# A change to a kernel

A Trainium2 kernel in Tile. Each change is traced through the code before it is run; then its result is given, and at the end why.

## The kernel

This version passes the check below.

~~~python
from collections import deque
from contextlib import ExitStack
import concourse.bass as bass
import concourse.tile as tile
from concourse import mybir
from concourse.masks import make_identity, make_upper_triangular
from concourse._compat import with_exitstack
F32 = mybir.dt.float32
I32 = mybir.dt.int32
AF = mybir.ActivationFunctionType
ALU = mybir.AluOpType
AX = mybir.AxisListType
PSUM = bass.MemoryType.PSUM
P = 128
AHEAD = 2
TS = 16
SC = 4
NS = 2
NH = 4
WINDOWS = (8, 7)
@with_exitstack
def kernel_body(
    ctx: ExitStack,
    tc: tile.TileContext,
    x: bass.AP,
    h0: bass.AP,
    w_ih: bass.AP,
    w_hh: bass.AP,
    b_ih: bass.AP,
    b_hh: bass.AP,
    w_gate: bass.AP,
    w_gate_up: bass.AP,
    w_down: bass.AP,
    w_sh_gate_up: bass.AP,
    w_sh_down: bass.AP,
    out: bass.AP,
):
    nc = tc.nc
    B, T, D = x.shape
    G3 = w_ih.shape[1]
    E = w_gate.shape[1]
    IM = w_down.shape[1]
    ISH = w_sh_down.shape[0]
    NQ = D // P
    NB = T // TS
    NSH = ISH // IM
    NF = IM // P
    assert B * TS == P and D == 512 and G3 == 3 * D and IM == 256 and ISH % IM == 0
    ends = [sum(WINDOWS[: w + 1]) for w in range(len(WINDOWS))]
    assert ends[-1] < NB
    WT = max(WINDOWS) * P
    NT = (2 * WT - E) // P + E
    NM = WT // P
    n_tiles = [(2 * w * P - E) // P + E for w in WINDOWS]
    def window_of(k):
        return next((w for w, e in enumerate(ends) if k < e), None)
    const = ctx.enter_context(tc.tile_pool(name="const", bufs=1))
    wts = ctx.enter_context(tc.tile_pool(name="wts", bufs=1))
    up_pool = ctx.enter_context(tc.tile_pool(name="up", bufs=3))
    down_pool = ctx.enter_context(tc.tile_pool(name="down", bufs=4))
    xpool = ctx.enter_context(tc.tile_pool(name="xpool", bufs=4))
    one = ctx.enter_context(tc.tile_pool(name="one", bufs=1))
    state = ctx.enter_context(tc.tile_pool(name="state", bufs=1))
    two = ctx.enter_context(tc.tile_pool(name="two", bufs=2))
    three = ctx.enter_context(tc.tile_pool(name="three", bufs=2))
    kept = ctx.enter_context(tc.tile_pool(name="kept", bufs=2 * max(WINDOWS) + 2))
    dram = ctx.enter_context(tc.tile_pool(name="dram", bufs=1, space=bass.MemoryType.DRAM))
    ps_gru = ctx.enter_context(tc.tile_pool(name="ps_gru", bufs=1, space=PSUM))
    ps_mm = ctx.enter_context(tc.tile_pool(name="ps_mm", bufs=3, space=PSUM))
    ps_t = ctx.enter_context(tc.tile_pool(name="ps_t", bufs=2, space=PSUM))
    ps_o = ctx.enter_context(tc.tile_pool(name="ps_o", bufs=1, space=PSUM))
    ctx.enter_context(tc.manual_schedule())
    x_tiles = {}
    def load_x(k, queue=nc.sync):
        xt = xpool.tile([P, D], F32, tag="x", name=f"x_{k}")
        queue.dma_start(xt, x[:, k * TS : (k + 1) * TS, :])
        x_tiles[k] = xt
    load_x(0, nc.scalar)
    wih = wts.tile([P, NQ, G3], F32, name="wih")
    for g in range(3):
        nc.sync.dma_start(
            wih[:, :, g * D : (g + 1) * D],
            w_ih[:, g * D : (g + 1) * D].rearrange("(q p) n -> p q n", p=P),
        )
    bias = const.tile([P, G3], F32, name="bias")
    nc.gpsimd.dma_start(bias, b_ih.partition_broadcast(P))
    bias_h = up_pool.tile([P, 2 * D], F32, tag="wu", name="bias_h")
    nc.gpsimd.dma_start(bias_h, b_hh[0 : 2 * D].partition_broadcast(P))
    h = state.tile([P, NQ, 32], F32, name="h")
    nc.vector.memset(h, 0.0)
    h0v = h0.rearrange("b (q j i) -> b j q i", q=NQ, j=4)
    for j in range(4):
        nc.gpsimd.dma_start(h[32 * j : 32 * j + B], h0v[:, j])
    whh = wts.tile([P, NQ, G3], F32, name="whh")
    for q in range(NQ):
        nc.sync.dma_start(whh[:, q, :], w_hh[q * P : (q + 1) * P, :])
    load_x(1)
    wg = wts.tile([P, NQ, E], F32, name="wg")
    wsu = [wts.tile([P, NQ, 2, IM], F32, name=f"wsu_{c}") for c in range(NSH)]
    wsd = [wts.tile([P, NF, D], F32, name=f"wsd_{c}") for c in range(NSH)]
    def load_shared():
        nc.sync.dma_start(wg, w_gate.rearrange("(q p) e -> p q e", p=P))
        up = w_sh_gate_up.rearrange("(q p) (two c f) -> p q two c f", p=P, two=2, f=IM)
        down = w_sh_down.rearrange("(c f p) n -> c p f n", p=P, f=NF)
        for c in range(NSH):
            for two_i in range(2):
                nc.sync.dma_start(wsu[c][:, :, two_i, :], up[:, :, two_i, c, :])
            nc.sync.dma_start(wsd[c], down[c])
    ident = const.tile([P, P], F32, name="ident")
    make_identity(nc, ident)
    seeds = [const.tile([P, SC, 2 * P], F32, name=f"seeds_{i}") for i in range(NS)]
    seeds_n = const.tile([P, SC, P], F32, name="seeds_n")
    seed_hn = const.tile([P, P], F32, name="seed_hn")
    states = [const.tile([P, NQ, 32], F32, name=f"hT_{i}") for i in range(NH)]
    for st in [*seeds, seeds_n, seed_hn, *states]:
        nc.vector.memset(st, 0.0)
    tri = const.tile([P, P], F32, name="tri")
    make_upper_triangular(nc, tri, val=1.0, diag=False)
    ones = const.tile([P, P], F32, name="ones")
    nc.gpsimd.memset(ones, 1.0)
    before = const.tile([P, E, E], F32, name="before")
    upto = const.tile([P, E, E], F32, name="upto")
    nc.gpsimd.memset(before, 0.0)
    nc.gpsimd.memset(upto, 0.0)
    for e in range(E):
        if e:
            nc.gpsimd.memset(before[:, e, 0:e], 1.0)
        nc.gpsimd.memset(upto[:, e, 0 : e + 1], 1.0)
    def counting(name, step, n, channel=0, pool=const):
        i = pool.tile([P, n], I32, tag="wd" if pool is down_pool else f"{name}_i", name=f"{name}_i")
        nc.gpsimd.iota(i, [[step, n]], base=0, channel_multiplier=channel)
        f = pool.tile([P, n], F32, tag="wd" if pool is down_pool else name, name=name)
        nc.vector.tensor_copy(f, i)
        return f
    part = counting("part", 0, 1, channel=1)
    first_place = counting("first_place", WT, E)
    full = counting("full", P, NM)
    entry = const.tile([P, 2, 2], F32, name="entry")
    vacant = up_pool.tile([P, P, 2], F32, tag="wu", name="vacant")
    along = counting("along", 1, P, pool=down_pool)
    nc.vector.memset(vacant[:, :, 0], 0.0)
    nc.vector.tensor_scalar(vacant[:, :, 1], along, 2.0 * WT, None, ALU.add)
    for i in range(2):
        nc.vector.tensor_scalar(entry[:, i, 0:1], part, 1.0, None, ALU.add)
        nc.vector.tensor_scalar(entry[:, i, 1:2], part, float(i * WT), None, ALU.add)
    gi = const.tile([P, 4, 3, P], F32, name="gi")
    gi_dram = [dram.tile([P, 4, 3 * P], F32, name=f"gid_{i}") for i in range(2)]
    nc.vector.tensor_tensor(
        bias[:, 0 : 2 * D], bias[:, 0 : 2 * D], bias_h, ALU.add
    )
    b_hn = b_hh[2 * D : G3].rearrange("(q j i) -> j q i", q=NQ, j=4)
    for j in range(4):
        nc.gpsimd.dma_start(
            seed_hn[32 * j : 32 * j + B].rearrange("p (q i) -> p q i", i=32),
            b_hn[j].partition_broadcast(B),
        )
    windows = range(len(WINDOWS))
    rows = [dram.tile([1 + n * P, D], F32, name=f"rows_{w}") for w, n in enumerate(WINDOWS)]
    results = [dram.tile([2 * WT + P, D], F32, name=f"results_{w}") for w in windows]
    lists = [dram.tile([E * NM + 1, P, 2], F32, name=f"list_{w}") for w in windows]
    none = up_pool.tile([1, D], F32, tag="wu", name="none")
    nc.gpsimd.memset(none, 0.0)
    for w in windows:
        nc.gpsimd.dma_start(rows[w][0:1, :], none)
        nc.gpsimd.dma_start(lists[w][:, :, :], vacant[0 : E * NM + 1])
    ps_rz = ps_gru.tile([P, 2 * P], F32, name="ps_rz")
    ps_n = ps_gru.tile([P, P], F32, name="ps_n")
    for ps in (ps_rz, ps_n):
        n = ps.shape[-1]
        nc.tensor.matmul(ps, seeds[0][:, 0, 0:P], seeds[0][:, 0, 0:n], start=True, stop=True)
    xT_of = {}
    def transpose_x(k):
        ps = ps_t.tile([P, NQ, P], F32, tag="tp", name=f"xTp_{k}")
        for q in range(NQ):
            nc.tensor.transpose(ps[:, q, :], x_tiles[k][:, q * P : (q + 1) * P], ident)
        xT = two.tile([P, NQ, P], F32, tag="xT", name=f"xT_{k}", bufs=1)
        nc.scalar.copy(xT, ps)
        xT_of[k] = xT
    def project(k, g):
        box = {}
        def piece(q):
            if q == 0:
                box["ps"] = ps_mm.tile([P, D], F32, tag="mm", name=f"gip_{k}_{g}")
            ps = box["ps"]
            nc.tensor.matmul(
                ps,
                xT_of[k][:, q, :],
                wih[:, q, g * D : (g + 1) * D],
                start=(q == 0),
                stop=(q == NQ - 1),
            )
            if q < NQ - 1:
                return
            nc.vector.tensor_tensor(
                gi[:, :, g, :].rearrange("p j (q i) -> p j q i", i=32),
                ps.rearrange("p (q j i) -> p j q i", j=4, i=32),
                bias[:, g * D : (g + 1) * D].rearrange("p (q j i) -> p j q i", j=4, i=32),
                ALU.add,
            )
            if g == 2:
                nc.sync.dma_start(
                    gi_dram[k % 2].rearrange("p j n -> p (j n)"),
                    gi.rearrange("p j a n -> p (j a n)"),
                )
                projected.add(k)
        return [(MM, lambda q=q: piece(q)) for q in range(NQ)]
    projected = set()
    def load_seeds(c):
        k, o = divmod(c * SC, TS)
        assert k in projected
        src = gi_dram[k % 2].rearrange("(b t) j n -> b j t n", t=TS)
        for j in range(4):
            to = slice(32 * j, 32 * j + B)
            nc.sync.dma_start(seeds_n[to], src[:, j, o : o + SC, 2 * P : 3 * P])
            nc.sync.dma_start(seeds[c % NS][to], src[:, j, o : o + SC, 0 : 2 * P])
        turned = two.tile([P, SC, NQ, 32], F32, tag="nT", name=f"nT_{c}")
        nT_of[c] = turned
    def turn_seeds(c):
        nc.vector.transpose(
            nT_of[c].rearrange("p t q b -> p (t q b)"), seeds_n.rearrange("p t a -> p (t a)")
        )
    nT_of = {}
    def open_gates(n, part):
        c, t = divmod(n, SC)
        if part == 0:
            nc.scalar.copy(ps_rz, seeds[c % NS][:, t, 0 : 2 * P])
        else:
            nc.scalar.copy(ps_n, seed_hn)
    whh_v = whh.rearrange("p q (a j i) -> p q a j i", j=4, i=32)
    hc_of = {}
    def step(n):
        k, t = divmod(n, TS)
        c, ts = divmod(n, SC)
        hT, new = states[n % NH], states[(n + 1) % NH][:, :, 0:B]
        for ps, lo, hi in ((ps_rz, 0, 2 * NQ), (ps_n, 2 * NQ, 3 * NQ)):
            for q in range(NQ):
                for j in range(4):
                    nc.tensor.matmul(
                        ps[32 * j : 32 * (j + 1), :].rearrange("p (a i) -> p a i", i=32),
                        hT[:, q, :],
                        whh_v[:, q, lo:hi, j, :],
                        start=False,
                        stop=(q == NQ - 1),
                        skip_group_check=True,
                    )
        gT = state.tile([P, 2 * NQ, 32], F32, tag="gT", name=f"gT_{n}")
        nc.vector.transpose(gT.rearrange("p a b -> p (a b)"), ps_rz)
        rz = state.tile([P, 2 * NQ, B], F32, tag="rz", name=f"rz_{n}")
        nc.scalar.activation(rz, gT[:, :, 0:B], AF.Sigmoid)
        if n + 1 < T:
            open_gates(n + 1, 0)
        gn = state.tile([P, NQ, 32], F32, tag="gn", name=f"gn_{n}")
        nc.vector.transpose(gn.rearrange("p a b -> p (a b)"), ps_n)
        nt = state.tile([P, NQ, B], F32, tag="nt", name=f"nt_{n}")
        nc.vector.tensor_tensor(nt, gn[:, :, 0:B], rz[:, 0:NQ, :], ALU.mult)
        nc.vector.tensor_tensor(nt, nT_of[c][:, ts, :, 0:B], nt, ALU.add)
        nn = state.tile([P, NQ, B], F32, tag="nn", name=f"nn_{n}")
        nc.scalar.activation(nn, nt, AF.Tanh)
        if n + 1 < T:
            open_gates(n + 1, 1)
        omz = state.tile([P, NQ, B], F32, tag="omz", name=f"omz_{n}")
        nc.vector.tensor_scalar(omz, rz[:, NQ:, :], -1.0, 1.0, ALU.mult, ALU.add)
        zh = state.tile([P, NQ, B], F32, tag="zh", name=f"zh_{n}")
        nc.vector.tensor_tensor(zh, rz[:, NQ:, :], hT[:, :, 0:B], ALU.mult)
        nc.vector.tensor_tensor(nn, omz, nn, ALU.mult)
        nc.vector.tensor_tensor(new, nn, zh, ALU.add)
        if t == 0:
            hc_of[k] = two.tile([P, NQ, P], F32, tag="hc", name=f"hc_{k}")
        nc.gpsimd.tensor_copy(
            hc_of[k].rearrange("p q (b t) -> p q b t", t=TS)[:, :, :, t], new
        )
    MM, TR = 0.86, 0.12
    lg_of, rank_of, chosen, weight_of, comb_of = {}, {}, {}, {}, {}
    places_of, count_of = {}, {}
    def choose(k):
        hc = hc_of[k]
        ps = ps_mm.tile([P, E], F32, tag="mm", name=f"lgp_{k}")
        for q in range(NQ):
            nc.tensor.matmul(ps, hc[:, q, :], wg[:, q, :], start=(q == 0), stop=(q == NQ - 1))
        lg = two.tile([P, E], F32, tag="lg", name=f"lg_{k}")
        nc.scalar.copy(lg, ps)
        lg_of[k] = lg
    def order_experts(k):
        lg = lg_of[k]
        of_j = lg.unsqueeze(1).broadcast_to([P, E, E])
        of_e = lg.unsqueeze(2).broadcast_to([P, E, E])
        gt = two.tile([P, E, E], F32, tag="gt", name=f"gt_{k}", bufs=1)
        eq = two.tile([P, E, E], F32, tag="eq", name=f"eq_{k}", bufs=1)
        nc.vector.tensor_tensor(gt, of_j, of_e, ALU.is_gt)
        nc.vector.tensor_tensor(eq, of_j, of_e, ALU.is_equal)
        nc.vector.tensor_tensor(eq, eq, before, ALU.mult)
        nc.vector.tensor_tensor(gt, gt, eq, ALU.add)
        rank = two.tile([P, E], F32, tag="rank", name=f"rank_{k}")
        nc.vector.tensor_reduce(rank, gt, AX.X, ALU.add)
        rank_of[k] = rank
    def weigh(k):
        lg, rank = lg_of.pop(k), rank_of.pop(k)
        ch = two.tile([P, 2, E], F32, tag="ch", name=f"ch_{k}")
        for i in range(2):
            nc.vector.tensor_scalar(ch[:, i, :], rank, float(i), None, ALU.is_equal)
        chosen[k] = ch
        gap8 = two.tile([P, E], F32, tag="gap8", name=f"gap8_{k}")
        nc.vector.tensor_tensor(gap8, ch[:, 0, :], ch[:, 1, :], ALU.subtract)
        nc.vector.tensor_tensor(gap8, gap8, lg, ALU.mult)
        gap = two.tile([P, 1], F32, tag="gap", name=f"gap_{k}")
        nc.vector.tensor_reduce(gap, gap8, AX.X, ALU.add)
        w2 = kept.tile([P, 2], F32, tag="w2", name=f"w2_{k}")
        nc.scalar.activation(w2[:, 0:1], gap, AF.Sigmoid)
        nc.scalar.activation(w2[:, 1:2], gap, AF.Sigmoid, scale=-1.0)
        weight_of[k] = w2
    def combine_weights(k):
        ch, w2 = chosen.pop(k), weight_of.pop(k)
        comb = two.tile([P, E], F32, tag="comb", name=f"comb_{k}", bufs=1)
        nc.vector.tensor_scalar(comb, ch[:, 0, :], w2[:, 0:1], None, ALU.mult)
        nc.vector.scalar_tensor_tensor(comb, ch[:, 1, :], w2[:, 1:2], comb, ALU.mult, ALU.add)
        comb_of[k] = comb
    def give_places(k):
        w = window_of(k)
        ch = chosen.pop(k)
        any_ = two.tile([P, E], F32, tag="any", name=f"any_{k}")
        nc.vector.tensor_tensor(any_, ch[:, 0, :], ch[:, 1, :], ALU.add)
        new = w not in count_of
        if new:
            count_of[w] = two.tile([P, E], F32, tag="count", name=f"count_{w}")
        ps = ps_mm.tile([P, E], F32, tag="mm", name=f"posp_{k}")
        nc.tensor.matmul(ps, tri, any_, start=True, stop=new)
        if not new:
            nc.tensor.matmul(ps, ones, count_of[w], start=False, stop=True)
        place = two.tile([P, E], F32, tag="place", name=f"place_{k}")
        nc.vector.tensor_tensor(place, ps, first_place, ALU.add)
        nc.vector.tensor_tensor(ch, ch, place.unsqueeze(1).broadcast_to([P, 2, E]), ALU.mult)
        plf = two.tile([P, 2], F32, tag="plf", name=f"plf_{k}")
        nc.vector.tensor_reduce(plf, ch, AX.X, ALU.add)
        pl = two.tile([P, 2], I32, tag="pl", name=f"pl_{k}")
        nc.vector.tensor_copy(pl, plf)
        said = two.tile([P, 2, 2], F32, tag="said", name=f"said_{k}")
        nc.vector.tensor_scalar(said, entry, float(first_token(k)), None, ALU.add)
        places_of[k] = pl, said
        if new:
            nc.vector.tensor_copy(count_of[w], any_)
        else:
            nc.vector.tensor_tensor(count_of[w], count_of[w], any_, ALU.add)
    def first_token(k):
        w = window_of(k)
        return (k - ends[w] + WINDOWS[w]) * P
    def send_rows(k):
        w, f = window_of(k), first_token(k)
        hc = hc_of[k]
        pl, said = places_of.pop(k)
        for i in range(2):
            nc.gpsimd.indirect_dma_start(
                out=lists[w].rearrange("r p v -> (r p) v"),
                out_offset=bass.IndirectOffsetOnAxis(ap=pl[:, i : i + 1], axis=0),
                in_=said[:, i, :],
                in_offset=None,
            )
        ps = ps_t.tile([P, D], F32, tag="tp", name=f"hrp_{k}")
        for q in range(NQ):
            nc.tensor.transpose(ps[:, q * P : (q + 1) * P], hc[:, q, :], ident)
        hr = two.tile([P, D], F32, tag="y", name=f"hr_{k}")
        nc.scalar.copy(hr, ps)
        nc.sync.dma_start(rows[w][1 + f : 1 + f + P, :], hr)
    steer_of, rows_of, laid = {}, {}, {}
    def small(shape, tag, w, dtype=F32, bufs=1):
        return two.tile([P, *shape], dtype, tag=tag, name=f"{tag}_{w}", bufs=bufs)
    def lay_tiles(w, part_no):
        if part_no == 0:
            ps = ps_mm.tile([P, E], F32, tag="mm", name=f"cntp_{w}")
            nc.tensor.matmul(ps, ones, count_of[w], start=True, stop=True)
            cnt = small([E], "cnt", w)
            nc.vector.tensor_copy(cnt, ps)
            laid["cnt"] = cnt
        elif part_no == 1:
            cnt = laid["cnt"]
            more = small([E, NM], "more", w)
            nc.vector.tensor_tensor(
                more,
                cnt.unsqueeze(2).broadcast_to([P, E, NM]),
                full.unsqueeze(1).broadcast_to([P, E, NM]),
                ALU.is_gt,
            )
            nt = small([E], "nte", w)
            nc.vector.tensor_reduce(nt, more, AX.X, ALU.add)
            ee = small([E, E], "ee", w)
            nc.vector.tensor_tensor(ee, upto, nt.unsqueeze(1).broadcast_to([P, E, E]), ALU.mult)
            cum = small([E], "cum", w)
            nc.vector.tensor_reduce(cum, ee, AX.X, ALU.add)
            laid.update(nt=nt, cum=cum)
        elif part_no == 2:
            past = small([E], "past", w)
            nc.vector.tensor_scalar(past, laid["cum"], part, None, ALU.is_le)
            ex = small([1], "ex", w)
            nc.vector.tensor_reduce(ex, past, AX.X, ALU.add)
            nc.vector.tensor_tensor(past, past, laid["nt"], ALU.mult)
            no = small([1], "no", w)
            nc.vector.tensor_reduce(no, past, AX.X, ALU.add)
            nc.vector.tensor_tensor(no, part, no, ALU.subtract)
            nc.vector.scalar_tensor_tensor(no, ex, float(NM), no, ALU.mult, ALU.add)
            at = small([1], "at", w, I32)
            nc.vector.tensor_scalar(at, no, float(E * NM), None, ALU.min)
            got = small([P, 2], "listed", w)
            nc.gpsimd.indirect_dma_start(
                out=got.rearrange("i p v -> i (p v)"),
                out_offset=None,
                in_=lists[w].rearrange("r p v -> r (p v)"),
                in_offset=bass.IndirectOffsetOnAxis(ap=at, axis=0),
            )
            laid.update(ex=ex, got=got)
        elif part_no == 3:
            spread = small([NT], "spread", w)
            nc.vector.tensor_scalar(
                spread, ident[:, 0:NT], laid["ex"], None, ALU.mult
            )
            ps = ps_mm.tile([P, NT], F32, tag="mm", name=f"exp_{w}")
            nc.tensor.matmul(ps, ones, spread, start=True, stop=True)
            steer = small([NT], "steer", w, I32, bufs=2)
            nc.vector.tensor_scalar(steer, ps, float(E - 1), None, ALU.min)
            steer_of[w] = steer
        else:
            ps = ps_t.tile([P, 2, P], F32, tag="tp", name=f"listp_{w}")
            for v in range(2):
                nc.tensor.transpose(ps[:, v, :], laid["got"][:, :, v], ident)
            ix = small([2, NT], "ix", w, I32, bufs=2)
            nc.vector.tensor_copy(ix, ps[:, :, 0:NT])
            rows_of[w] = ix
            laid.clear()
    po_of = {}
    def gated(ps, act, weight=None):
        nc.scalar.activation(act, ps[:, 0:IM], AF.Sigmoid)
        if weight is None:
            nc.vector.tensor_tensor(act, ps[:, 0:IM], act, ALU.mult)
        else:
            nc.vector.scalar_tensor_tensor(act, ps[:, 0:IM], weight, act, ALU.mult, ALU.mult)
        nc.vector.tensor_tensor(act, ps[:, IM : 2 * IM], act, ALU.mult)
    def unit(name, box, lhs, w_up, w_down_, weight, done, before_=None):
        def up(q):
            if q == 0:
                box["ps"] = ps_mm.tile([P, 2 * IM], F32, tag="mm", name=f"gu_{name}")
            nc.tensor.matmul(box["ps"], lhs(q), w_up(q), start=(q == 0), stop=(q == NQ - 1))
            if q == NQ - 1:
                act = three.tile([P, IM], F32, tag="act", name=f"act_{name}")
                gated(box["ps"], act, weight and weight())
                box["act"] = act
        def turn():
            ps = ps_t.tile([P, NF, P], F32, tag="tp", name=f"actTp_{name}")
            for f in range(NF):
                nc.tensor.transpose(ps[:, f, :], box["act"][:, f * P : (f + 1) * P], ident)
            actT = two.tile([P, NF, P], F32, tag="actT", name=f"actT_{name}")
            nc.scalar.copy(actT, ps)
            box["actT"] = actT
        def down(f):
            done(f, box["actT"][:, f, :], w_down_(f))
        return (
            [(NQ * TR, before_)] if before_ else [],
            [(MM, lambda q=q: up(q)) for q in range(NQ)],
            [(NF * TR, turn)],
            [(MM, lambda f=f: down(f)) for f in range(NF)],
        )
    def into_block(k, order, n):
        def done(f, lhs, rhs):
            if order == 0 and f == 0:
                po_of[k] = ps_o.tile([P, D], F32, tag="po", name=f"po_{k}")
            last = order == n - 1 and f == NF - 1
            nc.tensor.matmul(po_of[k], lhs, rhs, start=(order == 0 and f == 0), stop=last)
            if last:
                xt = x_tiles.pop(k)
                nc.vector.tensor_tensor(xt, po_of.pop(k), xt, ALU.add)
                if window_of(k) is None:
                    store(k, xt)
                else:
                    sum_dram[k] = dram.tile([P, D], F32, name=f"sum_{k}")
                    nc.sync.dma_start(sum_dram[k][:, :], xt)
        return done
    sum_dram = {}
    def store(k, xt):
        nc.sync.dma_start(out[:, k * TS : (k + 1) * TS, :], xt)
    def shared_unit(k, c, n):
        return unit(
            f"s{c}_{k}",
            {},
            lambda q: hc_of[k][:, q, :],
            lambda q: wsu[c][:, q].rearrange("p two f -> p (two f)"),
            lambda f: wsd[c][:, f, :],
            None,
            into_block(k, c, n),
        )
    def dense_unit(k, e, n):
        box = {}
        def fetch():
            box["wu"] = up_pool.tile([P, NQ, 2 * IM], F32, tag="wu", name=f"wue_{e}")
            box["wd"] = down_pool.tile([P, NF, D], F32, tag="wd", name=f"wde_{e}")
            nc.sync.dma_start(box["wu"], w_gate_up[e].rearrange("(q p) n -> p q n", p=P))
            nc.sync.dma_start(box["wd"], w_down[e].rearrange("(f p) n -> p f n", p=P))
        fetches.append((box, fetch))
        return unit(
            f"e{e}_{k}",
            box,
            lambda q: hc_of[k][:, q, :],
            lambda q: box["wu"][:, q, :],
            lambda f: box["wd"][:, f, :],
            lambda: comb_of[k][:, e : e + 1],
            into_block(k, NSH + e, n),
            before_=lambda: next_fetch(box),
        )
    fetches = deque()
    def next_fetch(box=None):
        if box is not None:
            assert fetches[0][0] is box, "order of units"
            fetches.popleft()
        for n, (b, f) in enumerate(list(fetches)[:AHEAD]):
            if "wu" not in b:
                f()
            if n == 0 and "rows" in b:
                b.pop("rows")()
    def tile_unit(w, i):
        box = {}
        def fetch_rows():
            box["xr"] = two.tile([P, D], F32, tag="xr", name=f"xr_{w}_{i}")
            nc.gpsimd.indirect_dma_start(
                out=box["xr"],
                out_offset=None,
                in_=rows[w][:, :],
                in_offset=bass.IndirectOffsetOnAxis(ap=rows_of[w][:, 0, i : i + 1], axis=0),
            )
        box["rows"] = fetch_rows
        def fetch():
            box["wu"] = up_pool.tile([P, NQ, 2 * IM], F32, tag="wu", name=f"wut_{w}_{i}")
            box["wd"] = down_pool.tile([P, NF, D], F32, tag="wd", name=f"wdt_{w}_{i}")
            e = nc.values_load(
                steer_of[w][0:1, i : i + 1],
                engines=(mybir.EngineType.SP,),
                min_val=0,
                max_val=E - 1,
            )
            nc.sync.dma_start(
                box["wu"],
                w_gate_up[bass.ds(e, 1)].rearrange("o (q p) n -> p (o q) n", p=P),
            )
            nc.sync.dma_start(
                box["wd"],
                w_down[bass.ds(e, 1)].rearrange("o (f p) n -> p (o f) n", p=P),
            )
        def before_():
            ps = ps_t.tile([P, NQ, P], F32, tag="tp", name=f"xrTp_{w}_{i}")
            for q in range(NQ):
                nc.tensor.transpose(ps[:, q, :], box["xr"][:, q * P : (q + 1) * P], ident)
            xrT = one.tile([P, NQ, P], F32, tag="xrT", name=f"xrT_{w}_{i}")
            nc.scalar.copy(xrT, ps)
            box["xrT"] = xrT
            next_fetch(box)
        def done(f, lhs, rhs):
            if f == 0:
                box["y"] = ps_mm.tile([P, D], F32, tag="mm", name=f"yp_{w}_{i}")
            nc.tensor.matmul(box["y"], lhs, rhs, start=(f == 0), stop=(f == NF - 1))
            if f == NF - 1:
                y = two.tile([P, D], F32, tag="y", name=f"y_{w}_{i}")
                nc.vector.tensor_copy(y, box["y"])
                nc.gpsimd.indirect_dma_start(
                    out=results[w][:, :],
                    out_offset=bass.IndirectOffsetOnAxis(
                        ap=rows_of[w][:, 1, i : i + 1], axis=0
                    ),
                    in_=y,
                    in_offset=None,
                )
        fetches.append((box, fetch))
        return unit(
            f"t{i}_{w}",
            box,
            lambda q: box["xrT"][:, q, :],
            lambda q: box["wu"][:, q, :],
            lambda f: box["wd"][:, f, :],
            None,
            done,
            before_=before_,
        )
    def collect(k):
        box = {}
        def gather():
            box["x"] = two.tile([P, D], F32, tag="sum", name=f"sumx_{k}", bufs=1)
            nc.sync.dma_start(box["x"], sum_dram[k][:, :])
            w, f = window_of(k), first_token(k)
            for i in range(2):
                box[i] = one.tile([P, D], F32, tag=f"got{i}", name=f"got{i}_{k}")
                nc.sync.dma_start(box[i], results[w][i * WT + f : i * WT + f + P, :])
        def add():
            xt, w2 = box["x"], weight_of.pop(k)
            for i in range(2):
                nc.vector.scalar_tensor_tensor(
                    xt, box[i], w2[:, i : i + 1], xt, ALU.mult, ALU.add
                )
            store(k, xt)
        return gather, add
    queue = deque()
    pipe = []
    def feed(stages):
        for u in list(pipe):
            queue.extend(u.pop(0))
            if not u:
                pipe.remove(u)
        if stages is not None:
            before_, up, turn, down = stages
            queue.extend(before_)
            queue.extend(up)
            pipe.append([turn, down])
    FIRST = object()
    def fill():
        while queue:
            queue.popleft()[1]()
    later = deque()
    def then(work):
        queue.append((0.0, work))
    transpose_x(0)
    for g in range(3):
        for _, work in project(0, g):
            work()
    nc.vector.transpose(states[0].rearrange("p q b -> p (q b)"), h.rearrange("p q i -> p (q i)"))
    for c in range(NS):
        load_seeds(c)
        if c == 0:
            turn_seeds(0)
    for part_no in range(2):
        open_gates(0, part_no)
    load_shared()
    tiles = deque()
    for k in range(NB):
        at = {}
        if k + 1 < NB:
            at[0] = [lambda k=k: transpose_x(k + 1)]
        if k > 0:
            at.setdefault(0, []).append(lambda k=k: choose(k - 1))
            for s, f in enumerate((order_experts, weigh, give_places, send_rows)):
                at[s + 1] = [lambda f=f, k=k: f(k - 1)]
        opens = k in ends
        if opens:
            w = ends.index(k)
            for s in range(5):
                at[s + 4] = at.get(s + 4, []) + [lambda w=w, s=s: lay_tiles(w, s)]
            at[9] = [next_fetch]
            last = k + (WINDOWS[w + 1] if w + 1 < len(WINDOWS) else 1)
            assert not tiles
            tiles.extend(tile_unit(w, i) for i in range(n_tiles[w]))
            dense = [dense_unit(NB - 1, e, NSH + E) for e in range(E)] if last == NB else []
        n_now = -(-len(tiles) // (last - k)) if tiles else 0
        mine = [tiles.popleft() for _ in range(n_now)]
        others = [project(k + 1, g) for g in range(3)] if k + 1 < NB else []
        if k > 0:
            others += [shared_unit(k - 1, c, NSH) for c in range(NSH)]
        order = list(others)
        for i, m in enumerate(mine):
            at_ = len(order) if opens else (i + 1) * len(others) // (len(mine) + 1) + i
            order.insert(at_, m)
        for u in order:
            if opens and mine and u is mine[0]:
                queue.append((0.0, FIRST))
            if isinstance(u, list):
                queue.extend(u)
            else:
                feed(u)
        if mine and not tiles:
            for _ in range(2):
                feed(None)
            for kk in range(ends[w] - WINDOWS[w], ends[w]):
                then(lambda kk=kk: later.extend(collect(kk)))
        over = 0.0
        for t in range(TS):
            n = k * TS + t
            step(n)
            if (n + 1) % SC == 0 and n + 1 < T:
                turn_seeds((n + 1) // SC)
                if (n + 1) // SC + NS - 1 < T // SC:
                    load_seeds((n + 1) // SC + NS - 1)
            if t == TS - 4 and k + 2 < NB:
                load_x(k + 2)
            if later:
                later.popleft()()
            for work in at.get(t, ()):
                work()
            left = max(1, (TS if k else TS - SC - 1) - t)
            room = sum(cost for cost, _ in queue) / left - over
            while queue and room > 0.5 * MM:
                cost, work = queue[0]
                if work is FIRST:
                    if t < 11:
                        break
                else:
                    work()
                    room -= cost
                queue.popleft()
            over = max(-room, 0.0) * (left > 1)
        fill()
    k = NB - 1
    choose(k)
    order_experts(k)
    weigh(k)
    combine_weights(k)
    for u in [*(shared_unit(k, c, NSH + E) for c in range(NSH)), *dense, None, None]:
        if later:
            later.popleft()()
        feed(u)
        fill()
    assert not later and not fetches and not pipe
_INS = [
    "x", "cond_2048", "L0_cond_W_ih", "L0_cond_W_hh", "L0_cond_b_ih", "L0_cond_b_hh",
    "L0_ffn_w_gate", "L0_ffn_w_gate_up", "L0_ffn_w_down", "L0_ffn_w_sh_gate_up", "L0_ffn_w_sh_down",
]
_OUTS = [((8, 256, 512), "float32")]
def kernel(**inputs):
    import numpy as _np
    import concourse.bacc as _bacc
    import concourse.tile as _tile
    from concourse import mybir as _mybir
    from concourse.bass_utils import run_bass_kernel_spmd as _run
    nc = _bacc.Bacc("TRN2", target_bir_lowering=False, num_devices=1)
    arrays, args = {}, []
    for name in _INS:
        a = _np.ascontiguousarray(inputs[name])
        arrays[f"in_{name}_dram"] = a
        args.append(nc.dram_tensor(f"in_{name}_dram", a.shape, _mybir.dt.from_np(a.dtype), kind="ExternalInput").ap())
    for i, (shape, dtype) in enumerate(_OUTS):
        dt = _mybir.dt.from_np(_np.dtype(dtype))
        args.append(nc.dram_tensor(f"out_{i}_dram", shape, dt, kind="ExternalOutput").ap())
    with _tile.TileContext(nc) as tc:
        kernel_body(tc, *args)
    r = _run(nc, [arrays], core_ids=[0])
    return r.results[0]["out_0_dram"]
~~~

## The check

Each version is built for the chip and then run in the instruction-level simulator with its race detector on. The run must end, and the outputs must be finite and agree with the reference within bounds. A version can fail by a data race, a semaphore race, a deadlock, NaN or inf, wrong values, a read of memory that it has not written, or a refusal by the build. The simulator fills memory that was never written with NaN and refuses most reads of bytes that still belong to an earlier tile. Tile gives a tile its slot at its first write; tiles of one tag take their slots in the order in which the code first writes them, while other ready work may be reordered; a deadlock over slots is found when the kernel is built.

## Change 1, to the kernel above

~~~diff
--- before.py
+++ after.py
@@ -12,7 +12,6 @@
 AX = mybir.AxisListType
 PSUM = bass.MemoryType.PSUM
 P = 128
-AHEAD = 2
 TS = 16
 SC = 4
 NS = 2
@@ -144,7 +143,13 @@
         nc.vector.tensor_scalar(entry[:, i, 0:1], part, 1.0, None, ALU.add)
         nc.vector.tensor_scalar(entry[:, i, 1:2], part, float(i * WT), None, ALU.add)
     gi = const.tile([P, 4, 3, P], F32, name="gi")
-    gi_dram = [dram.tile([P, 4, 3 * P], F32, name=f"gid_{i}") for i in range(2)]
+    gi_dram = [
+        [
+            dram.tile([4, B, TS, P], F32, name=f"gid_n_{i}"),
+            dram.tile([4, B, TS, 2 * P], F32, name=f"gid_rz_{i}"),
+        ]
+        for i in range(2)
+    ]
     nc.vector.tensor_tensor(
         bias[:, 0 : 2 * D], bias[:, 0 : 2 * D], bias_h, ALU.add
     )
@@ -197,25 +202,24 @@
                 bias[:, g * D : (g + 1) * D].rearrange("p (q j i) -> p j q i", j=4, i=32),
                 ALU.add,
             )
-            if g == 2:
-                nc.sync.dma_start(
-                    gi_dram[k % 2].rearrange("p j n -> p (j n)"),
-                    gi.rearrange("p j a n -> p (j a n)"),
-                )
-                projected.add(k)
+            if g > 0:
+                to = gi_dram[k % 2][g % 2].rearrange("j b t n -> (b t) j n")
+                if g == 1:
+                    nc.sync.dma_start(to.rearrange("p j (a n) -> p j a n", a=2), gi[:, :, 0:2, :])
+                else:
+                    nc.sync.dma_start(to, gi[:, :, 2, :])
+                    projected.add(k)
         return [(MM, lambda q=q: piece(q)) for q in range(NQ)]
     projected = set()
     def load_seeds(c):
         k, o = divmod(c * SC, TS)
         assert k in projected
-        src = gi_dram[k % 2].rearrange("(b t) j n -> b j t n", t=TS)
-        for j in range(4):
-            to = slice(32 * j, 32 * j + B)
-            nc.sync.dma_start(seeds_n[to], src[:, j, o : o + SC, 2 * P : 3 * P])
-            nc.sync.dma_start(seeds[c % NS][to], src[:, j, o : o + SC, 0 : 2 * P])
-        turned = two.tile([P, SC, NQ, 32], F32, tag="nT", name=f"nT_{c}")
-        nT_of[c] = turned
+        steps = slice(o, o + SC)
+        for tile_, src in zip((seeds_n, seeds[c % NS]), gi_dram[k % 2]):
+            for j in range(4):
+                nc.sync.dma_start(tile_[32 * j : 32 * j + B], src[j, :, steps, :])
     def turn_seeds(c):
+        nT_of[c] = two.tile([P, SC, NQ, 32], F32, tag="nT", name=f"nT_{c}", bufs=1)
         nc.vector.transpose(
             nT_of[c].rearrange("p t q b -> p (t q b)"), seeds_n.rearrange("p t a -> p (t a)")
         )
@@ -270,7 +274,7 @@
             hc_of[k].rearrange("p q (b t) -> p q b t", t=TS)[:, :, :, t], new
         )
     MM, TR = 0.86, 0.12
-    lg_of, rank_of, chosen, weight_of, comb_of = {}, {}, {}, {}, {}
+    lg_of, rank_of, chosen, any_of, weight_of, comb_of = {}, {}, {}, {}, {}, {}
     places_of, count_of = {}, {}
     def choose(k):
         hc = hc_of[k]
@@ -299,6 +303,9 @@
         for i in range(2):
             nc.vector.tensor_scalar(ch[:, i, :], rank, float(i), None, ALU.is_equal)
         chosen[k] = ch
+        any_ = two.tile([P, E], F32, tag="any", name=f"any_{k}")
+        nc.vector.tensor_tensor(any_, ch[:, 0, :], ch[:, 1, :], ALU.add)
+        any_of[k] = any_
         gap8 = two.tile([P, E], F32, tag="gap8", name=f"gap8_{k}")
         nc.vector.tensor_tensor(gap8, ch[:, 0, :], ch[:, 1, :], ALU.subtract)
         nc.vector.tensor_tensor(gap8, gap8, lg, ALU.mult)
@@ -317,8 +324,7 @@
     def give_places(k):
         w = window_of(k)
         ch = chosen.pop(k)
-        any_ = two.tile([P, E], F32, tag="any", name=f"any_{k}")
-        nc.vector.tensor_tensor(any_, ch[:, 0, :], ch[:, 1, :], ALU.add)
+        any_ = any_of.pop(k)
         new = w not in count_of
         if new:
             count_of[w] = two.tile([P, E], F32, tag="count", name=f"count_{w}")
@@ -405,14 +411,12 @@
                 in_=lists[w].rearrange("r p v -> r (p v)"),
                 in_offset=bass.IndirectOffsetOnAxis(ap=at, axis=0),
             )
-            laid.update(ex=ex, got=got)
+            spread = small([NT], "spread", w)
+            nc.vector.tensor_scalar(spread, ident[:, 0:NT], ex, None, ALU.mult)
+            laid.update(spread=spread, got=got)
         elif part_no == 3:
-            spread = small([NT], "spread", w)
-            nc.vector.tensor_scalar(
-                spread, ident[:, 0:NT], laid["ex"], None, ALU.mult
-            )
             ps = ps_mm.tile([P, NT], F32, tag="mm", name=f"exp_{w}")
-            nc.tensor.matmul(ps, ones, spread, start=True, stop=True)
+            nc.tensor.matmul(ps, ones, laid["spread"], start=True, stop=True)
             steer = small([NT], "steer", w, I32, bufs=2)
             nc.vector.tensor_scalar(steer, ps, float(E - 1), None, ALU.min)
             steer_of[w] = steer
@@ -503,11 +507,11 @@
             before_=lambda: next_fetch(box),
         )
     fetches = deque()
-    def next_fetch(box=None):
+    def next_fetch(box=None, ahead=1):
         if box is not None:
             assert fetches[0][0] is box, "order of units"
             fetches.popleft()
-        for n, (b, f) in enumerate(list(fetches)[:AHEAD]):
+        for n, (b, f) in enumerate(list(fetches)[:ahead]):
             if "wu" not in b:
                 f()
             if n == 0 and "rows" in b:
@@ -544,7 +548,7 @@
             ps = ps_t.tile([P, NQ, P], F32, tag="tp", name=f"xrTp_{w}_{i}")
             for q in range(NQ):
                 nc.tensor.transpose(ps[:, q, :], box["xr"][:, q * P : (q + 1) * P], ident)
-            xrT = one.tile([P, NQ, P], F32, tag="xrT", name=f"xrT_{w}_{i}")
+            xrT = two.tile([P, NQ, P], F32, tag="xrT", name=f"xrT_{w}_{i}")
             nc.scalar.copy(xrT, ps)
             box["xrT"] = xrT
             next_fetch(box)
@@ -592,17 +596,16 @@
             store(k, xt)
         return gather, add
     queue = deque()
-    pipe = []
+    under_way = {"up": None, "turn": None}
     def feed(stages):
-        for u in list(pipe):
-            queue.extend(u.pop(0))
-            if not u:
-                pipe.remove(u)
-        if stages is not None:
-            before_, up, turn, down = stages
-            queue.extend(before_)
-            queue.extend(up)
-            pipe.append([turn, down])
+        last, oldest = under_way["up"], under_way["turn"]
+        ups = last[1] if last else []
+        queue.extend(stages[0] if stages else [])
+        queue.extend(ups[: NQ // 2])
+        queue.extend(oldest[2] if oldest else [])
+        queue.extend(ups[NQ // 2 :])
+        queue.extend(oldest[3] if oldest else [])
+        under_way.update(up=stages, turn=last)
     FIRST = object()
     def fill():
         while queue:
@@ -625,18 +628,20 @@
     tiles = deque()
     for k in range(NB):
         at = {}
+        def when(t, cost, work):
+            at.setdefault(t, []).append((cost, work))
         if k + 1 < NB:
-            at[0] = [lambda k=k: transpose_x(k + 1)]
+            when(0, 0.65, lambda k=k: transpose_x(k + 1))
         if k > 0:
-            at.setdefault(0, []).append(lambda k=k: choose(k - 1))
-            for s, f in enumerate((order_experts, weigh, give_places, send_rows)):
-                at[s + 1] = [lambda f=f, k=k: f(k - 1)]
+            steps_ = ((choose, 0.95), (order_experts, 0), (weigh, 0), (give_places, 0.9), (send_rows, 0.9))
+            for t, (f, cost) in enumerate(steps_):
+                when(t, cost, lambda f=f, k=k: f(k - 1))
         opens = k in ends
         if opens:
             w = ends.index(k)
             for s in range(5):
-                at[s + 4] = at.get(s + 4, []) + [lambda w=w, s=s: lay_tiles(w, s)]
-            at[9] = [next_fetch]
+                when(s + 4, 0.4, lambda w=w, s=s: lay_tiles(w, s))
+            when(9, 0, lambda: next_fetch(ahead=2))
             last = k + (WINDOWS[w + 1] if w + 1 < len(WINDOWS) else 1)
             assert not tiles
             tiles.extend(tile_unit(w, i) for i in range(n_tiles[w]))
@@ -657,6 +662,8 @@
                 queue.extend(u)
             else:
                 feed(u)
+        if order and order[-1] is others[-1] and k > 0:
+            feed(None)
         if mine and not tiles:
             for _ in range(2):
                 feed(None)
@@ -674,10 +681,12 @@
                 load_x(k + 2)
             if later:
                 later.popleft()()
-            for work in at.get(t, ()):
+            for _, work in at.get(t, ()):
                 work()
             left = max(1, (TS if k else TS - SC - 1) - t)
-            room = sum(cost for cost, _ in queue) / left - over
+            later_on = sum(cost for s, pieces in at.items() if s >= t for cost, _ in pieces)
+            room = (sum(cost for cost, _ in queue) + later_on) / left - over
+            room -= sum(cost for cost, _ in at.get(t, ()))
             while queue and room > 0.5 * MM:
                 cost, work = queue[0]
                 if work is FIRST:
@@ -699,7 +708,7 @@
             later.popleft()()
         feed(u)
         fill()
-    assert not later and not fetches and not pipe
+    assert not later and not fetches and not any(under_way.values())
 _INS = [
     "x", "cond_2048", "L0_cond_W_ih", "L0_cond_W_hh", "L0_cond_b_ih", "L0_cond_b_hh",
     "L0_ffn_w_gate", "L0_ffn_w_gate_up", "L0_ffn_w_down", "L0_ffn_w_sh_gate_up", "L0_ffn_w_sh_down",
~~~

### Trace

1. Hunks in order.
- `AHEAD` goes; `next_fetch` gets `ahead=1`.
- `gi_dram`: two pairs of DRAM tiles, `[4,B,TS,P]` and `[4,B,TS,2P]`.
- `piece`: one DMA after g=1, one after g=2.
- `load_seeds`: new sources. `nT` is made in `turn_seeds`, bufs 2→1.
- `any_` moves from `give_places` to `weigh`, through `any_of`.
- `spread` moves from part 3 to part 2 of `lay_tiles`.
- `xrT` moves from pool `one` (1) to `two` (2).
- `feed` is rewritten around `under_way`. `at` carries costs, pacing counts them, and one `feed(None)` is added.
- The final assert is changed.

2. DRAM layout. g=1 picks `gi_dram[k%2][1]`, the rz tile; g=2 picks index 0, the n tile. `rearrange("j b t n -> (b t) j n")` merges b (stride TS·n) with t (stride n), which is legal. For rz the view is [128,4,2,128] against `gi[:, :, 0:2, :]`, also [128,4,2,128]. Partition p is b·16+t, as `load_x` lays it. The g=1 DMA follows the adds of g=0 and g=1, so both planes are written. `zip((seeds_n, seeds[c % NS]), gi_dram[k % 2])` pairs n with `seeds_n` [8,4,128] and rz with seeds [8,4,256]. In the rz row, column a·128+n holds plane a, as the old slice `0 : 2 * P` had it. On the SBUF side the partition is dim 0 only, which the Trainium skill's SBUF page asks for. `projected.add(k)` comes after both writes. Values match.

3. `nT` with one buffer. `turn_seeds(1)` runs after `step(3)`, whose add `nT_of[c][:, ts, :, 0:B]` was the last reader of chunk 0. The new write follows every old read in program order. `turn_seeds(0)` precedes step 0. Space: `nT` 4→2 KiB, `xrT` 2→4 KiB per partition, net zero.

4. `any_`, `spread`. `weigh(k)` at t=2 writes `any_of[k]` and `give_places` at t=3 pops it; `count` is updated from it as before. For k=15 it is only written. `spread` is written from `ex` in the same part, after its reduce; part 3 reads `laid["spread"]` before part 4 clears it.

5. `feed` order for units u0,u1,u2. feed(u0): before0. feed(u1): before1, up0. feed(u2): before2, up1[:2], turn0, up1[2:], down0. Is a box entry read before it exists? `turn` needs `act`, written by up0(3) one feed earlier; `down` follows `turn`. before1 reads `box["xr"]` of u1, fetched by `next_fetch` inside before0; u0's rows come from t=9. `FIRST` holds before0 until t≥11, while steer (t=7), ix (t=8) and the fetch (t=9) come earlier.

6. Slots under the longer lag. `xrT`: before(i+1) writes slot i+1 while up(i) is still to come; before(i+2) comes after up(i). Two suffice. `wu`: before(i+1) fetches i+2 with i and i+1 unread, three slots; up(i-1) was in feed(i). `wd`: before(i+2) fetches i+3 with i, i+1, i+2 unread, four slots; down(i-1) was in feed(i+1). With ahead=2 here `wd` would need five, but ahead=2 is used only at t=9, with nothing of an earlier window in flight; before0 then finds "wu" present in unit 1 and fetches its rows only. `act` bufs 2: turn0 comes before up1(3) makes the next one. `xr` bufs 2 holds the current and next unit.

7. `hc` has two slots, and `hc_{k+1}` is first written at step 16(k+1). Could the ups of `shared_unit(k-1)` slip past iteration k? The last tile index off an opening is m·L//(m+1)+m-1, with floor at most L-1, so `others[-1]` is last and the new `feed(None)` queues its ups. At k=8 and 15 tiles are last and push them. `fill()` then drains. Closed.

8. `x` has four slots: x_{k+2} loads at t=12 of iteration k and needs x_{k-2} finished. Its last down now sits in the first feed of iteration k, with its turn; the old code had it in the second feed. With L=3+NSH and NSH=1 the old code would delay it an iteration more, so NSH≥2. For NSH=2 and no tiles the queue costs 24·0.86+0.48≈21.1 plus 3.4 of `at`, about 1.53 per step. After 12 steps about 18.4-3.4=15 is done; the needed point is 12·0.86+0.24+1.72=12.3. With tiles, a feed comes after the first project, earlier still. At k=8 that feed lies before `FIRST`. Closed.

9. `assert k in projected` at t=11 needs all 12 pieces in the fills t=0..10. k=0: t=0 room (10.32+0.65)/11-0.65=0.35, none. t=1..7 one each (t=7 ends at the 0.43 tie). Either side of the tie: one there gives t=8 two, t=9 one, t=10 two, total 12; two there give t=8 one, t=9 one, t=10 two, total 12. Middle trip without tiles: 11·1.53-3.4=13.4 against 10.3. With four tiles and NSH=4 the order is p0 T p1 T p2 …, about 24 matmuls of 66 before p2 ends, well inside eleven steps.

10. Pool `ps_o`: downs keep fed order, so `po` of one block closes before the next opens. PSUM "mm": an up tile stays open across `turn` and possibly one `give_places` or part of `lay_tiles`; three slots, and the turn uses "tp". The zero-region warning concerns groups sharing a bank; separate tiles here have separate banks.

11. Ends. Iteration 14: three `feed(None)`, tiles flushed before `collect`. k=15: two `feed(None)`: first the last ups, then its turn and down. `sum_dram[14]` exists by then. Dense 0 is fetched by the last tile's `before_`; each dense `before_` pops its own box and fetches the next. The final None, None leave both `under_way` values None. The number of pops of `later` is unchanged: 16 items against 16 steps at k=15, and the final loop has the same length as before.

12. `when` appends into the current `at` and is called at once; the lambdas bind k, f, w, s. At t=4 of k=8 `send_rows` still precedes `lay_tiles(0)`.

13. Weighing. No fault was found. The riskiest access is the fourth `wd` slot across the later down; it closes because `next_fetch(box)` fetches just one ahead while down(i-1) is already issued in feed(i+1). The pacing assert at k=0 closes exactly at t=10. The forecast is a pass, with residual risk in the four-dimensional DMA view and the pacing.

Verdict before the run: it passes the check (chance of passing: 88 in 100).

### Result

The version passed the check. It also gave the right result on a Trainium2 chip.

## Why change 1 passed

A near version deadlocked:

~~~text
DeadlockException: Deadlock detected!
Tile hc_2_2184 (needed by I-2185, InstTensorCopy from kernel.py::275) is waiting for a slot of tag 'hc' of pool 'two' (bufs=2); all of that tag's slots are held by hc_0_331, hc_1_1209.
If the tiles on a line above must be live at the same time, raise bufs= for their tag or give some of them another tag.
  line 732, in kernel: with _tile.TileContext(nc) as tc:
~~~

From that version to this one:

~~~diff
--- before.py
+++ after.py
@@ -217,10 +217,8 @@
         steps = slice(o, o + SC)
         for tile_, src in zip((seeds_n, seeds[c % NS]), gi_dram[k % 2]):
-            nc.sync.dma_start(
-                tile_.rearrange("(j r) s a -> j r s a", r=32)[:, 0:B], src[:, :, steps, :]
-            )
-        turned = two.tile([P, SC, NQ, 32], F32, tag="nT", name=f"nT_{c}", bufs=1)
-        nT_of[c] = turned
+            for j in range(4):
+                nc.sync.dma_start(tile_[32 * j : 32 * j + B], src[j, :, steps, :])
     def turn_seeds(c):
+        nT_of[c] = two.tile([P, SC, NQ, 32], F32, tag="nT", name=f"nT_{c}", bufs=1)
         nc.vector.transpose(
             nT_of[c].rearrange("p t q b -> p (t q b)"), seeds_n.rearrange("p t a -> p (t a)")
@@ -665,4 +663,6 @@
             else:
                 feed(u)
+        if order and order[-1] is others[-1] and k > 0:
+            feed(None)
         if mine and not tiles:
             for _ in range(2):
~~~

The easiest place to break was the life of `hc_k`. Tag "hc" has two slots, and `hc_{k+2}` is first written by the copy in `step` at t=0 of iteration k+2. The new `feed` holds a unit's ups back until the next `feed`. Iteration 1 feeds the `shared_unit(0, c, NSH)` units, whose ups read `hc_of[0]`. Without a further `feed`, the last unit's ups would be queued only by the first `feed` of iteration 2, and they would be issued only after `step(32)` has issued the first write of `hc_2`.

The near version lacks `if order and order[-1] is others[-1] and k > 0: feed(None)`. Its message names exactly this: `hc_2_2184` waits for a slot held by `hc_0_331` and `hc_1_1209`. Here `feed(None)` queues those ups and `fill()` issues them before the next iteration. At k=8 and k=15 tiles come last, and their `feed` pushes the ups. The kernel before the change needed no such line, because its `feed` queued a unit's own ups at once.

The rule comes from the message and the stated check: a slot is taken at first write, so a reader issued after that write cannot free it if, in the order that `tc.manual_schedule()` fixes for its engine, it stands behind work that waits for that write. The near diff's `load_seeds` edit does not concern tag "hc".

The trace in hindsight. The forecast was right. Step 7 decided it: it asks whether the ups of `shared_unit(k-1)` can slip past iteration k and closes on the new `feed(None)`, the line the near version lacks. The recount agrees with 12 pieces by t=10 at k=0 on both sides of the tie, 12.28 against about 15 in step 8, four "wd" slots, and three `feed(None)` at k=14. Step 13 ranks "wd" as the riskiest, while the near run broke on "hc". Step 8's NSH≥2 is inferred from the earlier kernel passing, since the shape of `w_sh_down` is not printed. The pass, also on the chip, settles the doubts about the DMA view and the pacing.

To carry over. When a software pipeline starts holding a stage back by one unit, find the last unit of each iteration and check that its delayed reads are issued before the first write that needs the slot of the tile they read.
